# Retimed gathers, turns and operand sums, a seven-slot weight ring for the late pieces, relocated staging and rest tiles, and the dense term folded into the last top-layer entry as a split fp32r product

A Trainium2 kernel in raw Bass, reviewed for correctness before it was run.

## The reference

~~~python
import numpy as np
import jax
import jax.numpy as jnp
def _softmax(x, axis=-1):
    return jax.nn.softmax(x, axis=axis)
def _gelu(x):
    return jax.nn.gelu(x, approximate=True)
def _silu(x):
    return jax.nn.silu(x)
def _sigmoid(x):
    return jax.nn.sigmoid(x)
def _layernorm(x, axis=-1, eps=1e-05):
    m = jnp.mean(x, axis=axis, keepdims=True)
    v = jnp.var(x, axis=axis, keepdims=True)
    return (x - m) / jnp.sqrt(v + eps)
def _scatter_add(tgt, idx, src, axis=0):
    return tgt.at[idx].add(src)
def _segment_sum(src, seg, n):
    return jax.ops.segment_sum(src, seg, n)
kernel_name = 'mk_dlrm_tower_d1_rec_r8_a2825f'
def setup_inputs(seed: int=0):
    np.random.seed(seed)
    _w = jnp.asarray
    def _rec_inputs():
        import jax
        import jax.numpy as jnp
        _tk = jax.random.key(seed)
        dense_ctx = jax.random.normal(jax.random.fold_in(_tk, 190), (512, 16), jnp.float32)
        ids = jnp.stack([jax.random.randint(jax.random.fold_in(_tk, 200 + f), (512,), 0, v, jnp.int32) for f, v in enumerate([1250, 1250, 1250, 1250, 1000, 12500, 1250, 1000])], axis=1)
        tbl_0 = 0.05 * jax.random.normal(jax.random.fold_in(_tk, 500 + 0), (1250, 1024), jnp.float32)
        tbl_1 = 0.05 * jax.random.normal(jax.random.fold_in(_tk, 500 + 1), (1250, 1024), jnp.float32)
        tbl_2 = 0.05 * jax.random.normal(jax.random.fold_in(_tk, 500 + 2), (1250, 1024), jnp.float32)
        tbl_3 = 0.05 * jax.random.normal(jax.random.fold_in(_tk, 500 + 3), (1250, 1024), jnp.float32)
        tbl_4 = 0.05 * jax.random.normal(jax.random.fold_in(_tk, 500 + 4), (1000, 1024), jnp.float32)
        tbl_5 = 0.05 * jax.random.normal(jax.random.fold_in(_tk, 500 + 5), (12500, 1024), jnp.float32)
        tbl_6 = 0.05 * jax.random.normal(jax.random.fold_in(_tk, 500 + 6), (1250, 1024), jnp.float32)
        tbl_7 = 0.05 * jax.random.normal(jax.random.fold_in(_tk, 500 + 7), (1000, 1024), jnp.float32)
        _rk = jax.random.fold_in(_tk, 7)
        W_top1 = 0.0310087 * jax.random.normal(jax.random.fold_in(_tk, 801), (1040, 512), jnp.float32)
        W_top2 = 0.0441942 * jax.random.normal(jax.random.fold_in(_tk, 802), (512, 256), jnp.float32)
        W_top3 = 0.0625 * jax.random.normal(jax.random.fold_in(_tk, 803), (256, 1), jnp.float32)
        b_top1 = jnp.zeros((512,), jnp.float32)
        b_top2 = jnp.zeros((256,), jnp.float32)
        return (dense_ctx, ids, tbl_0, tbl_1, tbl_2, tbl_3, tbl_4, tbl_5, tbl_6, tbl_7, W_top1, b_top1, W_top2, b_top2, W_top3)
    dense_ctx, ids, tbl_0, tbl_1, tbl_2, tbl_3, tbl_4, tbl_5, tbl_6, tbl_7, W_top1, b_top1, W_top2, b_top2, W_top3 = _rec_inputs()
    def _L0_rec_setup():
        import jax, jax.numpy as jnp
        import numpy as np
        B, F, H = (1024, 8, 1024)
        def _linear_params(key, fan_in, fan_out):
            kw, kb = jax.random.split(key)
            w = jax.random.normal(kw, (fan_in, fan_out), dtype=jnp.float32) * 0.02
            b = jax.random.normal(kb, (fan_out,), dtype=jnp.float32) * 0.02
            return (w, b)
        key = jax.random.key(seed)
        ks = jax.random.split(key, 7)
        field_vectors = jax.random.normal(ks[0], (B, F, H), dtype=jnp.float32)
        Wn1, bn1 = _linear_params(ks[1], H, H)
        Wn2, bn2 = _linear_params(ks[2], H, H)
        Wa1, ba1 = _linear_params(ks[3], 2 * H, H)
        Wa2, ba2 = _linear_params(ks[4], H, H)
        Wo1, bo1 = _linear_params(ks[5], 2 * H, H)
        Wo2, bo2 = _linear_params(ks[6], H, H)
        not_idx = jnp.array([2, 3], dtype=jnp.int64)
        and_pairs = jnp.array([[0, 1], [2, 3]], dtype=jnp.int64)
        or_pairs = jnp.array([[4, 5]], dtype=jnp.int64)
        return {'field_vectors': field_vectors, 'Wn1': Wn1, 'bn1': bn1, 'Wn2': Wn2, 'bn2': bn2, 'Wa1': Wa1, 'ba1': ba1, 'Wa2': Wa2, 'ba2': ba2, 'Wo1': Wo1, 'bo1': bo1, 'Wo2': Wo2, 'bo2': bo2, 'not_idx': not_idx, 'and_pairs': and_pairs, 'or_pairs': or_pairs}
    _L0_rec_all = _L0_rec_setup()
    _L0_rec_in = {k: v for k, v in _L0_rec_all.items() if k in ('Wn1', 'bn1', 'Wn2', 'bn2', 'Wa1', 'ba1', 'Wa2', 'ba2', 'Wo1', 'bo1', 'Wo2', 'bo2', 'not_idx', 'and_pairs', 'or_pairs')}
    del _L0_rec_all
    return {'dense_ctx': dense_ctx, 'ids': ids, 'tbl_0': tbl_0, 'tbl_1': tbl_1, 'tbl_2': tbl_2, 'tbl_3': tbl_3, 'tbl_4': tbl_4, 'tbl_5': tbl_5, 'tbl_6': tbl_6, 'tbl_7': tbl_7, 'W_top1': W_top1, 'b_top1': b_top1, 'W_top2': W_top2, 'b_top2': b_top2, 'W_top3': W_top3, 'L0_rec_Wn1': _L0_rec_in['Wn1'], 'L0_rec_bn1': _L0_rec_in['bn1'], 'L0_rec_Wn2': _L0_rec_in['Wn2'], 'L0_rec_bn2': _L0_rec_in['bn2'], 'L0_rec_Wa1': _L0_rec_in['Wa1'], 'L0_rec_ba1': _L0_rec_in['ba1'], 'L0_rec_Wa2': _L0_rec_in['Wa2'], 'L0_rec_ba2': _L0_rec_in['ba2'], 'L0_rec_Wo1': _L0_rec_in['Wo1'], 'L0_rec_bo1': _L0_rec_in['bo1'], 'L0_rec_Wo2': _L0_rec_in['Wo2'], 'L0_rec_bo2': _L0_rec_in['bo2'], 'L0_rec_not_idx': _L0_rec_in['not_idx'], 'L0_rec_and_pairs': _L0_rec_in['and_pairs'], 'L0_rec_or_pairs': _L0_rec_in['or_pairs']}
def reference(dense_ctx, ids, tbl_0, tbl_1, tbl_2, tbl_3, tbl_4, tbl_5, tbl_6, tbl_7, W_top1, b_top1, W_top2, b_top2, W_top3, L0_rec_Wn1, L0_rec_bn1, L0_rec_Wn2, L0_rec_bn2, L0_rec_Wa1, L0_rec_ba1, L0_rec_Wa2, L0_rec_ba2, L0_rec_Wo1, L0_rec_bo1, L0_rec_Wo2, L0_rec_bo2, L0_rec_not_idx, L0_rec_and_pairs, L0_rec_or_pairs):
    import jax
    import jax.numpy as jnp
    def _L0_rec_ref(field_vectors, Wn1, bn1, Wn2, bn2, Wa1, ba1, Wa2, ba2, Wo1, bo1, Wo2, bo2, not_idx, and_pairs, or_pairs):
        import jax, jax.numpy as jnp
        import numpy as np
        B, F, H = (1024, 8, 1024)
        def _linear_params(key, fan_in, fan_out):
            kw, kb = jax.random.split(key)
            w = jax.random.normal(kw, (fan_in, fan_out), dtype=jnp.float32) * 0.02
            b = jax.random.normal(kb, (fan_out,), dtype=jnp.float32) * 0.02
            return (w, b)
        num_fields = field_vectors.shape[1]
        x_not = jnp.take(field_vectors, not_idx, axis=1)
        t = jnp.tanh(jax.nn.relu(x_not @ Wn1 + bn1) @ Wn2 + bn2)
        iv = field_vectors.at[:, not_idx, :].set(t)
        def pair_fuse(pairs, W1, b1, W2, b2):
            v = jnp.concatenate([jnp.take(iv, pairs[:, 0], axis=1), jnp.take(iv, pairs[:, 1], axis=1)], axis=-1)
            return jax.nn.relu(v @ W1 + b1) @ W2 + b2
        and_out = pair_fuse(and_pairs, Wa1, ba1, Wa2, ba2)
        or_out = pair_fuse(or_pairs, Wo1, bo1, Wo2, bo2)
        processed = jnp.zeros((num_fields,), dtype=field_vectors.dtype).at[and_pairs.reshape(-1)].set(1.0).at[or_pairs.reshape(-1)].set(1.0)
        remaining = 1.0 - processed
        sum_res = and_out.sum(axis=1) + or_out.sum(axis=1) + jnp.einsum('bfh,f->bh', iv, remaining)
        count = and_pairs.shape[0] + or_pairs.shape[0] + remaining.sum()
        return sum_res / count
    e = jnp.stack([tbl_0[ids[:, 0]], tbl_1[ids[:, 1]], tbl_2[ids[:, 2]], tbl_3[ids[:, 3]], tbl_4[ids[:, 4]], tbl_5[ids[:, 5]], tbl_6[ids[:, 6]], tbl_7[ids[:, 7]]], axis=1)
    z = _L0_rec_ref(e, L0_rec_Wn1, L0_rec_bn1, L0_rec_Wn2, L0_rec_bn2, L0_rec_Wa1, L0_rec_ba1, L0_rec_Wa2, L0_rec_ba2, L0_rec_Wo1, L0_rec_bo1, L0_rec_Wo2, L0_rec_bo2, L0_rec_not_idx, L0_rec_and_pairs, L0_rec_or_pairs)
    z = z.reshape(z.shape[0], -1)
    h = jnp.concatenate([z, dense_ctx], axis=1)
    h = jnp.maximum(h @ W_top1 + b_top1, 0.0)
    h = jnp.maximum(h @ W_top2 + b_top2, 0.0)
    y = h @ W_top3
    return y
_drawn_inputs = setup_inputs
def setup_inputs(seed=0):
    import zlib
    import numpy as np
    out = dict(_drawn_inputs(seed))
    spreads = {'b_top1': (0.0, 0.1), 'b_top2': (0.0, 0.1)}
    factors = {'tbl_0': 4.332,
     'tbl_1': 4.528,
     'tbl_2': 8.0,
     'tbl_3': 8.0,
     'tbl_4': 4.766,
     'tbl_5': 4.729,
     'L0_rec_Wn1': 8.0,
     'L0_rec_bn1': 8.0,
     'L0_rec_Wn2': 8.0,
     'L0_rec_bn2': 8.0,
     'L0_rec_Wa1': 2.948,
     'L0_rec_ba1': 3.815,
     'L0_rec_Wo1': 3.554,
     'L0_rec_bo1': 7.943,
     'L0_rec_Wo2': 2.855}
    for name, (base, spread) in spreads.items():
        noise = np.random.default_rng([zlib.crc32(name.encode()), seed]).standard_normal(out[name].shape)
        drawn = base * np.exp(spread * noise) if base else spread * noise
        out[name] = jnp.asarray(drawn.astype(out[name].dtype))
    for name, factor in factors.items():
        out[name] = (out[name] * factor).astype(out[name].dtype)
    return out
~~~

## The kernel before

This version passed the check below.

Parts that the change does not touch are left out, as marked.

~~~python
from contextlib import ExitStack
import concourse.bass as bass
from concourse import mybir
FP32 = mybir.dt.float32
FP32R = mybir.dt.float32r
INT32 = mybir.dt.int32
ALU = mybir.AluOpType
ACT = mybir.ActivationFunctionType
AX = mybir.AxisListType
P = 128
B = 512
F = 8
H = 1024
KT = H // P
Q = 4
QC = H // Q
GROUPS = B // 32
BT = B // P
D1, D2, DENSE = 512, 256, 16
TOP1_PIECES = D1 // P
SLOTS = 8
PAIR_SLOTS = SLOTS - 2
SLOT_BUF = [0, 1, 4, 5, 6, 7, 6, 7]
T0_BUF, T1_BUF = 0, 1
ROW_BUF, SETUP_BUF = 2, 7
V_BUF, Z_BUF, TOP_BUF, LAST_BUF = 4, 5, 6, 7
BN1, BN2, BA1, BO1, BA2, BO2, BT1, BT2, W3 = 0, 8, 16, 24, 32, 40, 48, 52, 54
COLS = 56
C_ROW4, C_ROW, C_FIELD, C_BUF = 0, 8, 16, 24
CONSTS = 32
I_TILE, I_PICK, I_GROUP = 0, BT * F, BT * F + SLOTS
INTS = I_GROUP + GROUPS * F
P1, P2, Q5, Q6, Q7, P4, Q3 = range(7)
BANK_A, BANK_B = 4, 0
def bank_of(m):
    return (m + 4) % 8
STAGE_ENTRY = [0, 7, 14]
STAGE_HALVES = [1, 1, 2]
OZ, TOP = 28, 36
ENTRIES = 38
QUARTERS_OF = [4] * OZ + [8] * (TOP - OZ) + [4] * 2
FIRST = [sum(QUARTERS_OF[:e]) for e in range(ENTRIES + 1)]
QUARTERS = FIRST[ENTRIES]
PIECES = QUARTERS // 2 + 1
DENSE_K = 8 * KT + TOP1_PIECES
# ... lines 46 to 53 left out
def last_half(e):
    return half_of(e) == STAGE_HALVES[stage_of(e)] - 1
def entry_of(s, j, half=0):
    return STAGE_ENTRY[s] + j * STAGE_HALVES[s] + half
def matrix_of(e):
    if e >= OZ:
        return 4 + (e - OZ) // 2
    return stage_of(e) + half_of(e)
LOADED = {P1: (0, 0), P2: (1, 0), Q7: (0, 1), Q3: (1, 1)}
ADDED = {Q5: (0, 1), Q6: (1, 1), Q7: (1, 1), P4: (1, 0)}
R_SLOT = 4
R_PIECES = [2 * e + h for s in range(3) for j in (P2, Q7, Q3) for half in range(STAGE_HALVES[s])
            for e in [entry_of(s, j, half)] for h in range(2)]
def raw_slot(n):
    if n >= 2 * OZ:
        return n % 4
    if n in R_PIECES:
        return R_SLOT + R_PIECES.index(n) % 3
    s, half = stage_of(n // 2), half_of(n // 2)
    return 2 * (half if s == 2 else s) + n % 2
RAW_LOADED, W_SUMMED = {}, {}
_loads, _sums = [0] * 7, [0] * 7
for _n in range(PIECES):
    _j, _slot = product_of(_n // 2) if _n < 2 * OZ else None, raw_slot(_n)
    if _j is None or _j in LOADED:
        _loads[_slot] += 16
    RAW_LOADED[_n] = _loads[_slot]
    if _j in ADDED:
        _sums[_slot] += 16
        W_SUMMED[_n] = _sums[_slot]
def x_done(e, kk):
    return 4 * e + 2 * kk + 2 if e < 2 else 8 + 2 * (e - 2) + kk + 1
P1_KEPT, Q6_KEPT, Q7_KEPT, STAGE_KEPT = 0, 4, 8, 12
C11_EV, C22_EV, C12_EV, STAGE_EV = 0, 4, 8, 12
S1, S3, S2, S4 = range(4)
SUMS_AT = {
    (0, S1, 0): (3, 5), (0, S3, 0): (4, 6), (0, S2, 0): (7, 8), (0, S4, 0): (12, 16),
    (1, S1, 0): (29, 30), (1, S3, 0): (31, 31), (1, S2, 0): (33, 35), (1, S4, 0): (39, 43),
    (2, S1, 0): (65, 67), (2, S1, 1): (68, 71), (2, S3, 0): (72, 74), (2, S2, 0): (75, 76),
    (2, S3, 1): (76, 77), (2, S2, 1): (79, 80), (2, S4, 0): (81, 82), (2, S4, 1): (83, 84),
}
SUMS = sorted((t, key, i) for key, at in SUMS_AT.items() for i, t in enumerate(at))
SUM_COUNT = {(*key, i): n + 1 for n, (t, key, i) in enumerate(SUMS)}
SPLIT_AT = {1: (3, 3), 2: (2, 3), TOP - 1: (3, 5), TOP: (0, 1)}
TURNS_AT = {1: (3, 3, 5, 5), 2: (11, 15, 19, 20), 3: (23, 24, 27, 34), 4: (37, 40, 45, 47),
            5: (55, 57, 59, 61), 6: (95, 97, 99, 101), 7: (109, 111, 113, 115)}
def sum_done(s, which, half, kk):
    return max(SUM_COUNT[s, which, half, i] for i in range(2)) if s == 0 else SUM_COUNT[s, which, half, kk]
def dlrm_tower(nc, table, ints, weights, cols, consts, identity, dense_t, w_dense, out, zero_row):
    table_quarters = table.rearrange("v (q c) -> (v q) c", q=Q)
    with ExitStack() as ctx:
        def sb(name, shape, dt):
            return ctx.enter_context(nc.sbuf_tensor(name, shape, dt))
        def sem(name):
            return ctx.enter_context(nc.semaphore(name))
        XR = sb("XR", [P, 8, KT, B], FP32)
        XO = sb("XO", [P, 8, 2, B], FP32R)
        WO = sb("WO", [P, 2, 2, 1024], FP32R)
        WR = sb("WR", [P, 7, 1024], FP32)
# ... lines 113 to 121 left out
        PS = ctx.enter_context(nc.psum_tensor("PS", [P, KT, B], FP32))
        XO_f = XO[:, :, :, :].rearrange("p k s b -> p k s b")
        WO_t = WO[:, :, :, :].rearrange("p r s (m k c) -> p r s m k c", m=2, k=4)
        def flat(buf):
            return XR[:, buf, :, :].rearrange("p k b -> p (k b)")
        setup_f = flat(SETUP_BUF)
# ... lines 128 to 141 left out
        both = scratch(2 * PAIR_SLOTS * F)
        sel = scratch(2 * PAIR_SLOTS)
        buf_f = scratch(PAIR_SLOTS)
        buf_d = scratch(PAIR_SLOTS)
        wt_prod = scratch(2 * F)
        wt = scratch(2)
        same = scratch(1)
        cnt = scratch(1)
        prods = scratch((SLOTS - 1) * GROUPS * F)
        Vf = flat(V_BUF)
        Lf = flat(LAST_BUF)
        dense_sb = Lf[0:DENSE, 0:B]
        w_dense_sb = Lf[0:DENSE, B:B + D1]
        h2 = [Lf[:, 2 * B + B * k:3 * B + B * k] for k in range(D2 // P)]
        y_sb = Lf[0:1, 4 * B:5 * B]
        ints_in, consts_in, ident_in_done, cols_in, dense_in, out_done = (
            sem(n) for n in ("ints_in", "consts_in", "ident_in", "cols_in", "dense_in", "out_done"))
        chain = sem("chain")
        rows0_ready, rows1_ready, ident_ready, setup_done = (
            sem(n) for n in ("rows0_ready", "rows1_ready", "ident_ready", "setup_done"))
        x0_in = [sem(f"x0_in{b}") for b in range(BT)]
        x0_turned, x0_raw = sem("x0_turned"), sem("x0_raw")
# ... lines 164 to 166 left out
        x_hi, x_lo = sem("x_hi"), sem("x_lo")
        quarter = sem("quarter")
        field_in = {(s, h): sem(f"field_in{s}_{h}") for s in range(1, SLOTS) for h in range(2)}
        turned = sem("turned")
        sums = sem("sums")
        kept, dve_ev, pair_sums = sem("kept"), sem("dve_ev"), sem("pair_sums")
        c_out = {c: sem(f"{c}_out") for c in ("C11", "C12", "C21", "C22")}
        or_out, zr_ready, z_out = sem("or_out"), sem("zr_ready"), sem("z_out")
        rest_in = [sem(f"rest_in{b}") for b in range(BT)]
        rest_used = sem("rest_used")
        top1_out, top_hi, top_lo = sem("top1_out"), sem("top_hi"), sem("top_lo")
        top2_done, h2_ready, y_done, y_ready = (sem(n) for n in ("top2_done", "h2_ready", "y_done", "y_ready"))
        def turned_count(slot, h):
            return 4 * (slot - 1) + 2 * h + 2
        def staging(slot, h):
            if slot in (6, 7):
                return flat(4 + h)[:, 0:8 * QC]
            if slot == 5:
                return flat(2 + h)[:, 0:8 * QC]
            return flat({1: 4, 2: 5, 3: 6, 4: 7}[slot])[:, 8 * QC * h:8 * QC * (h + 1)]
        def source(e, kk, regs):
            k = 2 * kk
            if e < OZ:
                s, j, half = stage_of(e), product_of(e), half_of(e)
                if s == 2 and j in (P1, P2, P4):
                    slot = (2 if j in (P1, P2) else 4) + half
# ... lines 193 to 212 left out
        BIAS = [BN1, BN2, BA1]
        FUNC = [ACT.Relu, ACT.Tanh, ACT.Relu]
# ... lines 215 to 235 left out
        def _(sp):
            sp.dma_start(int_in, ints).then_inc(ints_in, 16)
            def load(n):
                slot = raw_slot(n)
                sp.dma_start(raw_piece(slot), quadrant_rows(*block_rows(n))).then_inc(raw_in[slot], 16)
            def load_after(n, split):
                sp.wait_ge(w_lo, split + 1)
                load(n)
            load(0)
            load(1)
            for b in range(BT):
                sp.wait_ge(x0_in[b], 16)
            load(2)
            load(3)
            load(8)
            load(14)
            load(15)
            for n, split in ((9, 2), (12, 3), (13, 8), (16, 9), (28, 10), (29, 11), (17, 12), (22, 13), (23, 16),
                             (26, 17), (27, 22), (32, 23), (30, 24), (31, 25), (33, 26), (34, 27), (35, 32), (44, 33),
                             (45, 34), (46, 35), (47, 44), (52, 45), (53, 46), (54, 47), (56, 48), (57, 49), (58, 50),
                             (59, 51), (55, 52)):
                load_after(n, split)
            for n in range(60, PIECES - 1):
                load_after(n, n - 4)
            sp.wait_ge(x_lo, x_done(OZ + 3, 1))
            sp.dma_start(dense_sb, dense_t).then_inc(dense_in, 16)
            sp.dma_start(w_dense_sb, w_dense).then_inc(dense_in, 16)
            last = PIECES - 1
            sp.wait_ge(w_lo, last - 3)
            sp.dma_start(WR[:, raw_slot(last), :],
                         weights[DENSE_K:DENSE_K + 1, :, :].rearrange("o p c -> p (o c)"))\
                .then_inc(raw_in[raw_slot(last)], 16)
            sp.wait_ge(y_ready, 1)
            sp.dma_start(out.rearrange("b o -> o b"), y_sb).then_inc(out_done, 16)
            sp.wait_ge(out_done, 16)
        @block.gpsimd
        def _(pool):
            pool.wait_ge(rows0_ready, 1)
            for b in range(BT):
                pool.indirect_dma_start(flat(ROW_BUF)[:, H * b:H * (b + 1)], None, table,
                                        bass.IndirectOffsetOnAxis(ap=rows0[:, b:b + 1], axis=0)).then_inc(x0_in[b], 16)
            def gather_half(slot, h):
                to = staging(slot, h)
                for g in range(8):
                    pool.indirect_dma_start(
                        to[:, QC * g:QC * (g + 1)], None, table_quarters,
                        bass.IndirectOffsetOnAxis(ap=rows[:, slot - 1, 8 * h + g:8 * h + g + 1], axis=0),
                    ).then_inc(field_in[slot, h], 16)
            def add_quadrant(n, split):
                e, h, slot = n // 2, n % 2, raw_slot(n)
                kh, mh = ADDED[product_of(e)]
                if split is None:
                    pool.wait_ge(raw_in[slot], RAW_LOADED[n])
                else:
                    pool.wait_ge(w_lo, split + 1)
                pool.dma_start(raw_piece(slot), quadrant_rows(8 * matrix_of(e) + 4 * mh + 2 * h, kh),
                               accum_op=ALU.add).then_inc(w_sum[slot], 16)
            def add_piece(s, j, h, half=0):
                e = entry_of(s, j, half)
                before = None if j == Q7 else entry_of(s, {Q5: P1, Q6: Q5, P4: Q6}[j], half)
                add_quadrant(2 * e + h, None if before is None else 2 * before + h)
            pool.wait_ge(rows1_ready, 1)
            gather_half(1, 0)
            add_piece(0, Q5, 0)
            add_piece(0, Q5, 1)
            gather_half(1, 1)
            pool.wait_ge(setup_done, 1)
            add_piece(0, Q7, 0)
            add_piece(0, Q6, 0)
            add_piece(0, Q7, 1)
            add_piece(0, Q6, 1)
            for h in range(2):
                gather_half(2, h)
                add_piece(0, P4, h)
            for h in range(2):
                gather_half(3, h)
            for j in (Q5, Q6):
                for h in range(2):
                    add_piece(1, j, h)
            for h in range(2):
                gather_half(4, h)
                add_piece(1, Q7, h)
            for h in range(2):
                add_piece(1, P4, h)
            pool.wait_ge(sums, sum_done(1, S4, 0, 1))
            pool.wait_ge(x_lo, x_done(entry_of(1, Q7), 1))
            for h in range(2):
                gather_half(5, h)
            for j in (Q5, Q6, Q7, P4):
                for half in range(2):
                    for h in range(2):
                        add_piece(2, j, h, half)
            for slot in (6, 7):
                for h in range(2):
                    if slot == 6:
                        pool.wait_ge(x_lo, x_done(entry_of(2, Q6, h), 1))
                        pool.wait_ge(sums, sum_done(2, S4, h, 1))
                    else:
                        pool.wait_ge(turned, turned_count(6, h))
                    gather_half(slot, h)
            pool.wait_ge(turned, turned_count(7, 0))
            pool.wait_ge(x_lo, x_done(entry_of(2, Q3, 0), 1))
            for f in range(F):
                for b in range(BT):
                    if f:
                        pool.wait_ge(rest_in[b], 16 * f)
                    pool.indirect_dma_start(
                        Vf[:, H * b:H * (b + 1)], None, table,
                        bass.IndirectOffsetOnAxis(ap=rows_rest[:, b, f:f + 1], axis=0),
                        compute_op=ALU.add if f else ALU.bypass,
                    ).then_inc(rest_in[b], 16)
        @block.scalar
        def _(act):
            act.dma_start(cst, consts).then_inc(consts_in, 16)
            act.dma_start(ident_in, identity).then_inc(ident_in_done, 16)
            act.dma_start(col[:, :], cols).then_inc(cols_in, 16)
            def split_w(n):
# ... lines 353 to 357 left out
                if n >= 2:
                    act.wait_ge(quarter, 2 * n - 2)
                nc.scalar.activation(WO[:, n % 2, 0, :], WR[:, slot, :], ACT.Copy).then_inc(w_hi, 1)
            def split_x(e, kk):
                act.wait_ge(quarter, FIRST[e - 1])
                s1 = 4 * (e % 2) + 2 * kk
                scale = 1.0
                if e < OZ:
                    s, j, half = stage_of(e), product_of(e), half_of(e)
                    if j in (Q5, Q6, Q7, Q3):
                        act.wait_ge(sums, sum_done(s, {Q5: S1, Q6: S2, Q7: S3, Q3: S4}[j], half, kk))
                    elif s == 0:
                        act.wait_ge(turned, turned_count(1, 1))
                    elif s == 1:
                        act.wait_ge(c_out[{P1: "C21", P2: "C22", P4: "C12"}[j]], 2 * kk + 2)
                    else:
                        for c in ("C11", "C21") if j == P1 else ("C12", "C22"):
                            act.wait_ge(c_out[c], 8)
                        act.wait_ge(turned, turned_count((4 if j == P4 else 2) + half, 1))
                    if j in (Q6, Q7):
                        scale = -1.0
                elif e < OZ + 4:
                    act.wait_ge(turned, turned_count(6 + (e - OZ) // 2, 1))
                elif e < OZ + 6:
                    act.wait_ge(pair_sums, 4 * (e % 2) + 2 * kk + 2)
                elif e < TOP:
                    act.wait_ge(or_out, 4 * (e % 2) + 2 * kk + 2)
                else:
                    act.wait_ge(z_out, 4 * (e % 2) + 2 * kk + 2)
                nc.scalar.activation(XO[:, s1:s1 + 2, 0, :], source(e, kk, regs), ACT.Copy, scale=scale)\
                    .then_inc(x_hi, 1)
# ... lines 389 to 397 left out
            def evacuate(t):
                e = max(i for i in range(ENTRIES) if FIRST[i] <= t)
                m = t - FIRST[e]
                if e < OZ:
# ... lines 402 to 404 left out
                    if j in (P1, Q6, Q7):
                        which, n = {P1: ("C11", P1_KEPT), Q6: ("C12", Q6_KEPT), Q7: ("C22", Q7_KEPT)}[j]
                        act.wait_ge(quarter, t + 1)
                        if e == 0:
                            act.wait_ge(x0_turned, KT)
                        elif s == 2 and j == P1:
                            act.wait_ge(turned, turned_count(5, 0))
                        nc.scalar.activation(place(s, which, m), PS[:, BANK_A + m, :], ACT.Copy).then_inc(kept, 1)
                    elif j == P4:
                        act.wait_ge(quarter, t + 1)
                        if s == 2:
                            act.wait_ge(turned, turned_count(5, 1))
                        nc.scalar.activation(place(s, "C21", m), PS[:, BANK_A + m, :], FUNC[s],
                                             bias=bias_of(s, "C21", m)).then_inc(c_out["C21"], 1)
                    elif j == Q3:
                        activate(s, "C12", C12_EV, m)
                elif e == OZ + 3:
                    act.wait_ge(quarter, t + 1)
                    if m == 0:
                        act.wait_ge(pair_sums, KT)
                    nc.scalar.activation(XR[:, 3, m, :], PS[:, bank_of(m), :], ACT.Relu,
                                         bias=col[:, BO1 + m:BO1 + m + 1])\
                        .then_inc(or_out, 1)
                elif e == TOP + 1:
                    act.wait_ge(quarter, t + 1)
                    nc.scalar.activation(XR[:, TOP_BUF, m, :], PS[:, bank_of(m), :], ACT.Relu,
                                         bias=col[:, BT1 + m:BT1 + m + 1])\
                        .then_inc(top1_out, 1)
                    act.wait_ge(top1_out, m + 1)
                    nc.scalar.activation(XO[:, m, 0, :], XR[:, TOP_BUF, m, :], ACT.Copy).then_inc(top_hi, 1)
            split_w(0)
            split_w(1)
            for half in range(2):
                for k in range(4 * half, 4 * half + 4):
                    act.wait_ge(x0_turned, k + 1)
                    nc.scalar.activation(XO[:, k, 0, :], PS[:, k % 4, :], ACT.Copy).then_inc(x_hi, 1)
                for k in range(4 * half, 4 * half + 4):
                    act.wait_ge(x_lo, k + 1)
                    nc.scalar.activation(XR[:, 0, k, :], PS[:, k % 4, :], ACT.Copy).then_inc(x0_raw, 1)
            act.wait_ge(cols_in, 16)
            regs = {}
            for e in range(ENTRIES):
                n_q = QUARTERS_OF[e]
                split_at = SPLIT_AT.get(e, (1, 2))
                for m in range(n_q):
                    t = FIRST[e] + m
                    if t and t % 2 == 0:
                        split_w(t // 2 + 1)
                    for kk in range(2):
                        if m == split_at[kk] and 2 <= e + 1 < ENTRIES:
                            split_x(e + 1, kk)
                    if t:
                        evacuate(t - 1)
                    if t > 2:
                        activate_later(t - 3)
                    if t == 24:
# ... lines 461 to 467 left out
            act.wait_ge(y_done, 1)
            nc.scalar.activation(y_sb, PS[0:1, 2, :], ACT.Copy).then_inc(y_ready, 1)
        @block.vector
        def _(dve):
            links = [0]
            def link(ins):
                links[0] += 1
                ins.then_inc(chain, 1)
                dve.wait_ge(chain, links[0])
            V_ = nc.vector
            gf = "p (g f) -> p g f"
# ... lines 479 to 481 left out
            row_bf = row_t.rearrange(gf, f=F)
            dve.wait_ge(ints_in, 16)
            dve.wait_ge(consts_in, 16)
            V_.tensor_tensor(hot_sf, int_in[:, I_PICK:I_PICK + SLOTS].unsqueeze(2).broadcast_to([P, SLOTS, F]),
                             cst[:, C_FIELD:C_FIELD + F].unsqueeze(1).broadcast_to([P, SLOTS, F]), ALU.is_equal)
# ... lines 487 to 492 left out
            link(V_.scalar_tensor_tensor(out=row4_gf, in0=int_in[:, I_GROUP:I_GROUP + GROUPS * F].rearrange(gf, f=F),
                                         scalar=float(Q), in1=cst[:, C_ROW4:C_ROW4 + F].unsqueeze(1)
                                         .broadcast_to([P, GROUPS, F]), op0=ALU.mult, op1=ALU.add))
            def slot_rows(first, n):
                for s in range(first, first + n):
                    last = V_.tensor_tensor(prods[:, (s - 1) * GROUPS * F:s * GROUPS * F].rearrange(gf, f=F), row4_gf,
# ... lines 499 to 504 left out
            slot_rows(1, 1).then_inc(rows1_ready, 1)
            dve.wait_ge(ident_in_done, 16)
            V_.tensor_copy(ident[:, :], ident_in).then_inc(ident_ready, 1)
            V_.tensor_reduce(in_pair, hot[:, 2 * F:].rearrange("p (s f) -> p f s", f=F), AX.X, ALU.max)
# ... lines 509 to 511 left out
            def split_w(n):
                dve.wait_ge(w_hi, n + 1)
                V_.tensor_tensor(WO[:, n % 2, 1, :], WR[:, raw_slot(n), :], WO[:, n % 2, 0, :].bitcast(FP32),
                                 ALU.subtract).then_inc(w_lo, 1)
            slot_rows(2, 6)
            split_w(0)
# ... lines 518 to 574 left out
            def operand_sum(s, which, half, i):
                def made(w, part):
                    dve.wait_ge(sums, SUM_COUNT[s, w, half, part])
                if s == 0:
                    sl = slice(256 * i, 256 * i + 256)
                    a11, a12, a21, a22 = (XR[:, b, k:k + 4, sl] for b in (0, 1) for k in (0, 4))
                    s1, s3, s2, s4 = XR[:, 2, 4:8, sl], a21, a11, a12
                    if which == S1:
                        dve.wait_ge(turned, turned_count(1, i))
                    elif which == S3:
                        dve.wait_ge(x0_raw, 4)
                    elif which == S4:
                        dve.wait_ge(x0_raw, KT)
                else:
                    k = 2 * i
                    lo, hi = slice(k, k + 2), slice(4 + k, 6 + k)
                    if s == 1:
                        a11, a12, a21, a22 = XR[:, 3, lo, :], XR[:, 3, hi, :], XR[:, 2, lo, :], XR[:, 2, hi, :]
                        s1, s3, s2, s4 = XR[:, 1, hi, :], a21, a11, a12
                        if which == S1:
                            for c in ("C11", "C12"):
                                dve.wait_ge(c_out[c], 2 * i + 2)
                    else:
                        a11, a12, a21, a22 = (of_slot(slot + half, k0) for slot in (2, 4) for k0 in (k, 4 + k))
                        s1, s3 = XR[:, 2 + half, hi, :], XR[:, 6 + half, lo, :]
                        s2, s4 = XR[:, 4 + half, lo, :], XR[:, 4 + half, hi, :]
                        if which == S1:
                            for c in ("C11", "C12", "C21", "C22"):
                                dve.wait_ge(c_out[c], 8)
                            dve.wait_ge(turned, turned_count(4 + half, 1))
                if which == S3:
                    made(S1, i)
# ... lines 607 to 613 left out
                else:
                    out, one, two = s1, a21, a22
                V_.tensor_tensor(out, one, two, ALU.subtract).then_inc(sums, 1)
            def combine(t, products):
                e = max(i for i in range(ENTRIES) if FIRST[i] <= t)
# ... lines 619 to 622 left out
                to, n, op = {P2: ("C11", P1_KEPT, ALU.add), Q7: ("C22", Q7_KEPT, ALU.subtract),
                             Q3: ("C12", Q6_KEPT, ALU.subtract)}[j]
                dve.wait_ge(kept, STAGE_KEPT * s + n + m + 1)
                if j != Q7:
                    dve.wait_ge(quarter, t + 1)
                V_.tensor_tensor(place(s, to, m), PS[:, BANK_B + m, :], place(s, to, m), op).then_inc(dve_ev, 1)
            def evacuate(t):
                e = max(i for i in range(ENTRIES) if FIRST[i] <= t)
# ... lines 631 to 633 left out
                if e == TOP - 1:
                    dve.wait_ge(quarter, t + 1)
                    V_.scalar_tensor_tensor(out=XR[:, Z_BUF, m, :], in0=PS[:, bank_of(m), :], scalar=inv[:, 0:1],
                                            in1=XR[:, 0, m, :], op0=ALU.mult, op1=ALU.add).then_inc(z_out, 1)
                elif e == TOP + 1:
                    dve.wait_ge(top_hi, m + 1)
                    V_.tensor_tensor(XO[:, m, 1, :], XR[:, TOP_BUF, m, :], XO[:, m, 0, :].bitcast(FP32), ALU.subtract)\
                        .then_inc(top_lo, 1)
            def pair_sum(t):
# ... lines 643 to 646 left out
                c, other = ("C11", "C21") if product_of(e) == P4 else ("C12", "C22")
                for which in (c, other):
                    dve.wait_ge(c_out[which], 8 + m + 1)
                V_.tensor_tensor(place(2, c, m), place(2, c, m), place(2, other, m), ALU.add).then_inc(pair_sums, 1)
            regs = {}
            for e in range(ENTRIES):
                split_at = SPLIT_AT.get(e, (1, 2))
                for m in range(QUARTERS_OF[e]):
                    t = FIRST[e] + m
                    if t:
                        evacuate(t - 1)
                        combine(t - 1, (Q3,))
                    if t > 1:
                        combine(t - 2, (P2, Q7))
                    if t and t % 2 == 0:
                        split_w(t // 2 + 1)
                    for kk in range(2):
                        if m == split_at[kk] and 2 <= e + 1 < ENTRIES:
                            split_x(e + 1, kk)
# ... lines 666 to 671 left out
                    for at, key, i in SUMS:
                        if at == t:
                            operand_sum(*key, i)
                    if t == 24:
                        regs.update(pair_regs(dve, range(2, SLOTS)))
                    if FIRST[OZ + 4] <= t < FIRST[OZ + 4] + 8:
                        k = t - FIRST[OZ + 4]
                        if k == 0:
                            dve.wait_ge(x_lo, x_done(OZ + 3, 1))
                        V_.tensor_scalar(XR[:, 0, k, :], XR[:, 0, k, :], wti[:, 0:1], final_bias[:, k:k + 1],
                                         ALU.mult, ALU.add).then_inc(zr_ready, 1)
                        dve.wait_ge(zr_ready, 2 * k + 1)
                        V_.scalar_tensor_tensor(out=XR[:, 0, k, :], in0=XR[:, 1, k, :], scalar=wti[:, 1:2],
                                                in1=XR[:, 0, k, :], op0=ALU.mult, op1=ALU.add).then_inc(zr_ready, 1)
            evacuate(QUARTERS - 1)
        @block.tensor
        def _(pe):
            def product(bank, slot, i, x0, first, last, before_k=None):
                for k in range(4):
                    if before_k is not None:
                        before_k(k)
                    for n, (ws, xs) in enumerate(((0, 0), (0, 1), (1, 0))):
                        mm = nc.tensor.matmul(PS[:, bank, :], WO_t[:, slot, ws, i, k, :], XO[:, x0 + k, xs, :],
                                              start=first and k == 0 and n == 0, stop=last and k == 3 and n == 2,
                                              skip_group_check=True)
                return mm
            def entry(e, first, last, bank_free):
                for m in range(QUARTERS_OF[e]):
                    t = FIRST[e] + m
                    if t % 2 == 0:
                        pe.wait_ge(w_lo, t // 2 + 1)
                    if first:
                        bank_free(m)
                    product(bank_of(m), t // 2 % 2, t % 2, 4 * (e % 2), first, last,
                            (lambda k: k % 2 or pe.wait_ge(x_lo, x_done(e, k // 2))) if m == 0 else None)\
                        .then_inc(quarter, 1)
            pe.wait_ge(ident_ready, 1)
            def turn_x0(b, k):
                tile = flat(ROW_BUF)[:, H * b:H * (b + 1)].rearrange("p (c k) -> p k c", k=KT)
                return nc.tensor.transpose(PS[:, k % 4, P * b:P * (b + 1)], tile[:, k, :], ident[:, :].bitcast(FP32))
            for b in range(BT):
                pe.wait_ge(x0_in[b], 16)
                for k in range(4):
                    turn = turn_x0(b, k)
                    if b == BT - 1:
                        turn.then_inc(x0_turned, 1)
            for e in range(OZ):
                s, j, half = stage_of(e), product_of(e), half_of(e)
                def bank_ready(m, s=s, j=j):
                    if j == P1 and s:
                        pe.wait_ge(c_out["C21"], 4 * (s - 1) + m + 1)
                    elif j == P2 and s == 0:
                        pe.wait_ge(x0_raw, 4 + m + 1)
                    elif j == P2:
                        pe.wait_ge(dve_ev, STAGE_EV * (s - 1) + C12_EV + m + 1)
                    elif j == Q5:
                        pe.wait_ge(dve_ev, STAGE_EV * s + C11_EV + m + 1)
                    elif j == Q6:
                        pe.wait_ge(kept, STAGE_KEPT * s + P1_KEPT + m + 1)
                    elif j == Q7:
                        pe.wait_ge(kept, STAGE_KEPT * s + Q6_KEPT + m + 1)
                    elif j == P4:
                        pe.wait_ge(kept, STAGE_KEPT * s + Q7_KEPT + m + 1)
                    elif j == Q3:
                        pe.wait_ge(dve_ev, STAGE_EV * s + C22_EV + m + 1)
                fresh = j in (P1, P2, Q5) and half == 0
                x0, bank0 = 4 * (e % 2), BANK_B if j in (P2, Q5, Q3) else BANK_A
                for m in range(4):
                    t = FIRST[e] + m
                    if t % 2 == 0:
                        pe.wait_ge(w_lo, t // 2 + 1)
                    if half == 0:
                        bank_ready(m)
                    def x_there(k, e=e):
                        if e < 2:
                            pe.wait_ge(x_lo, 4 * e + k + 1)
                        elif k % 2 == 0:
                            pe.wait_ge(x_lo, x_done(e, k // 2))
                    product(bank0 + m, t // 2 % 2, t % 2, x0, fresh, last_half(e), x_there if m == 0 else None)\
                        .then_inc(quarter, 1)
                    if t == 0:
                        for k in range(4, KT):
                            pe.wait_ge(x0_raw, k - 3)
                            for b in range(BT):
                                turn = turn_x0(b, k)
                            turn.then_inc(x0_turned, 1)
            def or_free(m):
                if m < 4:
                    pe.wait_ge(c_out["C21"], 8 + m + 1)
                else:
                    pe.wait_ge(dve_ev, 2 * STAGE_EV + C12_EV + m - 4 + 1)
            def no_wait(m):
                pass
            def z_free(m):
                pe.wait_ge(or_out, m + 1)
            entry(OZ, True, False, or_free)
            for e in (OZ + 1, OZ + 2, OZ + 3):
                entry(e, False, e == OZ + 3, no_wait)
            entry(OZ + 4, True, False, z_free)
            entry(OZ + 5, False, False, no_wait)
            for b in range(BT):
                pe.wait_ge(rest_in[b], 16 * F)
            for m in range(KT):
                for b in range(BT):
                    tile = Vf[:, H * b:H * (b + 1)].rearrange("p (c k) -> p k c", k=KT)
                    nc.tensor.matmul(PS[:, bank_of(m), P * b:P * (b + 1)], tile[:, m, :], ident[:, :].bitcast(FP32),
                                     start=False, stop=False, skip_group_check=True)
            for e in (OZ + 6, OZ + 7):
                entry(e, False, e == OZ + 7, no_wait)
            pe.wait_ge(dense_in, 32)
            for m in range(TOP1_PIECES):
                pe.wait_ge(z_out, m + 1)
                nc.tensor.matmul(PS[:, bank_of(m), :], w_dense_sb[:, P * m:P * (m + 1)], dense_sb, start=True, stop=False,
                                 skip_group_check=True)
            entry(TOP, False, False, no_wait)
            entry(TOP + 1, False, True, no_wait)
            last = PIECES - 1
            pe.wait_ge(w_lo, last + 1)
            w2 = WO[:, last % 2, :, :].rearrange("p s (k m c) -> p s k m c", k=D1 // P, m=D2 // P)
            for k in range(D1 // P):
                pe.wait_ge(top_lo, k + 1)
                for m in range(D2 // P):
                    for n, (ws, xs) in enumerate(((0, 0), (0, 1), (1, 0))):
                        mm = nc.tensor.matmul(PS[:, m, :], w2[:, ws, k, m, :], XO[:, k, xs, :],
                                              start=k == 0 and n == 0, stop=k == D1 // P - 1 and n == 2)
                    if k == D1 // P - 1:
                        mm.then_inc(top2_done, 1)
            for k in range(D2 // P):
                pe.wait_ge(h2_ready, k + 1)
                mm = nc.tensor.matmul(PS[0:1, 2, :], col[:, W3 + k:W3 + k + 1], h2[k],
                                      start=k == 0, stop=k == D2 // P - 1)
            mm.then_inc(y_done, 1)
def kernel(**inputs):
    import numpy as np
# ... lines 806 to 810 left out
    zero_row = int(starts[-1])
    def cut(w, m_tiles=KT):
        return w.reshape(P, KT, P, m_tiles).transpose(3, 0, 1, 2).reshape(m_tiles, P, KT * P)
    wa1, wo1 = a["L0_rec_Wa1"], a["L0_rec_Wo1"]
# ... lines 815 to 829 left out
    arrays = {
        "table": np.concatenate([*tables, np.zeros((1, H), np.float32)]),
        "ints": np.concatenate([by_tile, np.broadcast_to(picks, (P, SLOTS)), np.tile(by_group, (Q, 1))], axis=1),
# ... lines 833 to 841 left out
    for name, x in arrays.items():
        arrays[name] = x = np.ascontiguousarray(x)
        args.append(nc.dram_tensor(name, x.shape, mybir.dt.from_np(x.dtype), kind="ExternalInput").ap())
    out = nc.dram_tensor("out", (B, 1), FP32, kind="ExternalOutput").ap()
# ... lines 846 to 849 left out
~~~

## The change

The change aims to shorten stalls. Late weight pieces rotate through all seven `WR` slots instead of four. Gathers for slots 2, 4 and 6 are issued earlier, into staging areas that are already free, and the DVE turns and operand sums are rescheduled to match. The "rest" rows move into the upper halves of buffers 4 and 5, so their gather need not wait for slot 7's staging. The 16-row fp32 dense matmul becomes one fp32r matmul over 96 partitions (hi·hi, lo·hi, hi·lo in three 32-row groups), accumulated at the end of entry `TOP + 1`.

~~~diff
--- before.py
+++ after.py
@@ -16,8 +16,9 @@
 QC = H // Q
 GROUPS = B // 32
 BT = B // P
 D1, D2, DENSE = 512, 256, 16
+DG = 32
 TOP1_PIECES = D1 // P
 SLOTS = 8
 PAIR_SLOTS = SLOTS - 2
 SLOT_BUF = [0, 1, 4, 5, 6, 7, 6, 7]
@@ -65,9 +66,9 @@
 R_PIECES = [2 * e + h for s in range(3) for j in (P2, Q7, Q3) for half in range(STAGE_HALVES[s])
             for e in [entry_of(s, j, half)] for h in range(2)]
 def raw_slot(n):
     if n >= 2 * OZ:
-        return n % 4
+        return (n - 2 * OZ) % 7
     if n in R_PIECES:
         return R_SLOT + R_PIECES.index(n) % 3
     s, half = stage_of(n // 2), half_of(n // 2)
     return 2 * (half if s == 2 else s) + n % 2
@@ -86,18 +87,18 @@
 P1_KEPT, Q6_KEPT, Q7_KEPT, STAGE_KEPT = 0, 4, 8, 12
 C11_EV, C22_EV, C12_EV, STAGE_EV = 0, 4, 8, 12
 S1, S3, S2, S4 = range(4)
 SUMS_AT = {
-    (0, S1, 0): (3, 5), (0, S3, 0): (4, 6), (0, S2, 0): (7, 8), (0, S4, 0): (12, 16),
-    (1, S1, 0): (29, 30), (1, S3, 0): (31, 31), (1, S2, 0): (33, 35), (1, S4, 0): (39, 43),
+    (0, S1, 0): (2, 5), (0, S3, 0): (3, 7), (0, S2, 0): (8, 9), (0, S4, 0): (12, 13),
+    (1, S1, 0): (29, 30), (1, S3, 0): (31, 31), (1, S2, 0): (33, 35), (1, S4, 0): (37, 39),
     (2, S1, 0): (65, 67), (2, S1, 1): (68, 71), (2, S3, 0): (72, 74), (2, S2, 0): (75, 76),
     (2, S3, 1): (76, 77), (2, S2, 1): (79, 80), (2, S4, 0): (81, 82), (2, S4, 1): (83, 84),
 }
 SUMS = sorted((t, key, i) for key, at in SUMS_AT.items() for i, t in enumerate(at))
 SUM_COUNT = {(*key, i): n + 1 for n, (t, key, i) in enumerate(SUMS)}
 SPLIT_AT = {1: (3, 3), 2: (2, 3), TOP - 1: (3, 5), TOP: (0, 1)}
-TURNS_AT = {1: (3, 3, 5, 5), 2: (11, 15, 19, 20), 3: (23, 24, 27, 34), 4: (37, 40, 45, 47),
-            5: (55, 57, 59, 61), 6: (95, 97, 99, 101), 7: (109, 111, 113, 115)}
+TURNS_AT = {1: (1, 1, 5, 5), 2: (15, 16, 19, 23), 3: (24, 27, 28, 32), 4: (36, 40, 43, 44),
+            5: (52, 55, 56, 59), 6: (95, 99, 103, 107), 7: (111, 112, 117, 119)}
 def sum_done(s, which, half, kk):
     return max(SUM_COUNT[s, which, half, i] for i in range(2)) if s == 0 else SUM_COUNT[s, which, half, kk]
 def dlrm_tower(nc, table, ints, weights, cols, consts, identity, dense_t, w_dense, out, zero_row):
     table_quarters = table.rearrange("v (q c) -> (v q) c", q=Q)
@@ -147,12 +148,14 @@
         wt = scratch(2)
         same = scratch(1)
         cnt = scratch(1)
         prods = scratch((SLOTS - 1) * GROUPS * F)
-        Vf = flat(V_BUF)
+        def rest_tile(b):
+            k = 4 + 2 * (b % 2)
+            return XR[:, V_BUF + b // 2, k:k + 2, :].rearrange("p k b -> p (k b)")
         Lf = flat(LAST_BUF)
-        dense_sb = Lf[0:DENSE, 0:B]
-        w_dense_sb = Lf[0:DENSE, B:B + D1]
+        dense_raw = Lf[0:3 * DG, 0:B + D1]
+        dense_x, dense_w = XO[0:3 * DG, 3, 0, :], XO[0:3 * DG, 3, 1, :]
         h2 = [Lf[:, 2 * B + B * k:3 * B + B * k] for k in range(D2 // P)]
         y_sb = Lf[0:1, 4 * B:5 * B]
         ints_in, consts_in, ident_in_done, cols_in, dense_in, out_done = (
             sem(n) for n in ("ints_in", "consts_in", "ident_in", "cols_in", "dense_in", "out_done"))
@@ -172,16 +175,16 @@
         kept, dve_ev, pair_sums = sem("kept"), sem("dve_ev"), sem("pair_sums")
         c_out = {c: sem(f"{c}_out") for c in ("C11", "C12", "C21", "C22")}
         or_out, zr_ready, z_out = sem("or_out"), sem("zr_ready"), sem("z_out")
         rest_in = [sem(f"rest_in{b}") for b in range(BT)]
-        rest_used = sem("rest_used")
+        dense_zero, dense_hi, dense_lo = sem("dense_zero"), sem("dense_hi"), sem("dense_lo")
         top1_out, top_hi, top_lo = sem("top1_out"), sem("top_hi"), sem("top_lo")
         top2_done, h2_ready, y_done, y_ready = (sem(n) for n in ("top2_done", "h2_ready", "y_done", "y_ready"))
         def turned_count(slot, h):
             return 4 * (slot - 1) + 2 * h + 2
         def staging(slot, h):
             if slot in (6, 7):
-                return flat(4 + h)[:, 0:8 * QC]
+                return flat({(6, 0): 3, (6, 1): 4, (7, 0): 5, (7, 1): 4}[slot, h])[:, 0:8 * QC]
             if slot == 5:
                 return flat(2 + h)[:, 0:8 * QC]
             return flat({1: 4, 2: 5, 3: 6, 4: 7}[slot])[:, 8 * QC * h:8 * QC * (h + 1)]
         def source(e, kk, regs):
@@ -252,17 +255,19 @@
             load(15)
             for n, split in ((9, 2), (12, 3), (13, 8), (16, 9), (28, 10), (29, 11), (17, 12), (22, 13), (23, 16),
                              (26, 17), (27, 22), (32, 23), (30, 24), (31, 25), (33, 26), (34, 27), (35, 32), (44, 33),
                              (45, 34), (46, 35), (47, 44), (52, 45), (53, 46), (54, 47), (56, 48), (57, 49), (58, 50),
-                             (59, 51), (55, 52)):
+                             (59, 51), (55, 52), (60, 53), (61, 54), (62, 55)):
                 load_after(n, split)
-            for n in range(60, PIECES - 1):
-                load_after(n, n - 4)
+            for n in range(63, PIECES - 1):
+                load_after(n, n - 7)
             sp.wait_ge(x_lo, x_done(OZ + 3, 1))
-            sp.dma_start(dense_sb, dense_t).then_inc(dense_in, 16)
-            sp.dma_start(w_dense_sb, w_dense).then_inc(dense_in, 16)
+            sp.wait_ge(dense_zero, 1)
+            for i in range(3):
+                sp.dma_start(dense_raw[DG * i:DG * i + DENSE, 0:B], dense_t).then_inc(dense_in, 16)
+                sp.dma_start(dense_raw[DG * i:DG * i + DENSE, B:], w_dense).then_inc(dense_in, 16)
             last = PIECES - 1
-            sp.wait_ge(w_lo, last - 3)
+            sp.wait_ge(w_lo, last - 6)
             sp.dma_start(WR[:, raw_slot(last), :],
                          weights[DENSE_K:DENSE_K + 1, :, :].rearrange("o p c -> p (o c)"))\
                 .then_inc(raw_in[raw_slot(last)], 16)
             sp.wait_ge(y_ready, 1)
@@ -273,11 +278,11 @@
             pool.wait_ge(rows0_ready, 1)
             for b in range(BT):
                 pool.indirect_dma_start(flat(ROW_BUF)[:, H * b:H * (b + 1)], None, table,
                                         bass.IndirectOffsetOnAxis(ap=rows0[:, b:b + 1], axis=0)).then_inc(x0_in[b], 16)
-            def gather_half(slot, h):
+            def gather_half(slot, h, groups=range(8)):
                 to = staging(slot, h)
-                for g in range(8):
+                for g in groups:
                     pool.indirect_dma_start(
                         to[:, QC * g:QC * (g + 1)], None, table_quarters,
                         bass.IndirectOffsetOnAxis(ap=rows[:, slot - 1, 8 * h + g:8 * h + g + 1], axis=0),
                     ).then_inc(field_in[slot, h], 16)
@@ -299,49 +304,56 @@
             add_piece(0, Q5, 0)
             add_piece(0, Q5, 1)
             gather_half(1, 1)
             pool.wait_ge(setup_done, 1)
+            add_piece(0, Q6, 0)
+            gather_half(2, 0, range(4))
+            add_piece(0, Q6, 1)
             add_piece(0, Q7, 0)
-            add_piece(0, Q6, 0)
             add_piece(0, Q7, 1)
-            add_piece(0, Q6, 1)
+            gather_half(2, 0, range(4, 8))
+            gather_half(2, 1)
             for h in range(2):
-                gather_half(2, h)
                 add_piece(0, P4, h)
             for h in range(2):
                 gather_half(3, h)
-            for j in (Q5, Q6):
-                for h in range(2):
-                    add_piece(1, j, h)
+            gather_half(4, 0)
             for h in range(2):
-                gather_half(4, h)
+                add_piece(1, Q5, h)
+            gather_half(4, 1)
+            for h in range(2):
+                add_piece(1, Q6, h)
                 add_piece(1, Q7, h)
             for h in range(2):
                 add_piece(1, P4, h)
             pool.wait_ge(sums, sum_done(1, S4, 0, 1))
             pool.wait_ge(x_lo, x_done(entry_of(1, Q7), 1))
             for h in range(2):
                 gather_half(5, h)
-            for j in (Q5, Q6, Q7, P4):
+            for half in range(2):
+                for h in range(2):
+                    add_piece(2, Q5, h, half)
+            pool.wait_ge(turned, turned_count(5, 1))
+            gather_half(6, 0)
+            for j in (Q6, Q7, P4):
                 for half in range(2):
                     for h in range(2):
                         add_piece(2, j, h, half)
-            for slot in (6, 7):
-                for h in range(2):
-                    if slot == 6:
-                        pool.wait_ge(x_lo, x_done(entry_of(2, Q6, h), 1))
-                        pool.wait_ge(sums, sum_done(2, S4, h, 1))
-                    else:
-                        pool.wait_ge(turned, turned_count(6, h))
-                    gather_half(slot, h)
-            pool.wait_ge(turned, turned_count(7, 0))
-            pool.wait_ge(x_lo, x_done(entry_of(2, Q3, 0), 1))
+            pool.wait_ge(x_lo, x_done(entry_of(2, Q6, 0), 1))
+            pool.wait_ge(sums, sum_done(2, S4, 0, 1))
+            gather_half(6, 1)
+            pool.wait_ge(x_lo, x_done(entry_of(2, Q6, 1), 1))
+            pool.wait_ge(sums, sum_done(2, S4, 1, 1))
+            gather_half(7, 0)
+            pool.wait_ge(turned, turned_count(6, 1))
+            gather_half(7, 1)
+            pool.wait_ge(x_lo, x_done(entry_of(2, Q3, 1), 1))
             for f in range(F):
                 for b in range(BT):
                     if f:
                         pool.wait_ge(rest_in[b], 16 * f)
                     pool.indirect_dma_start(
-                        Vf[:, H * b:H * (b + 1)], None, table,
+                        rest_tile(b), None, table,
                         bass.IndirectOffsetOnAxis(ap=rows_rest[:, b, f:f + 1], axis=0),
                         compute_op=ALU.add if f else ALU.bypass,
                     ).then_inc(rest_in[b], 16)
         @block.scalar
@@ -412,9 +424,9 @@
                         nc.scalar.activation(place(s, which, m), PS[:, BANK_A + m, :], ACT.Copy).then_inc(kept, 1)
                     elif j == P4:
                         act.wait_ge(quarter, t + 1)
                         if s == 2:
-                            act.wait_ge(turned, turned_count(5, 1))
+                            act.wait_ge(turned, turned_count(6, 0))
                         nc.scalar.activation(place(s, "C21", m), PS[:, BANK_A + m, :], FUNC[s],
                                              bias=bias_of(s, "C21", m)).then_inc(c_out["C21"], 1)
                     elif j == Q3:
                         activate(s, "C12", C12_EV, m)
@@ -447,8 +459,13 @@
                 n_q = QUARTERS_OF[e]
                 split_at = SPLIT_AT.get(e, (1, 2))
                 for m in range(n_q):
                     t = FIRST[e] + m
+                    if t == FIRST[TOP + 1]:
+                        act.wait_ge(dense_in, 16 * 6)
+                        act.wait_ge(quarter, t)
+                        for i, to in enumerate((dense_x, dense_w)):
+                            nc.scalar.activation(to, dense_raw[:, B * i:B * (i + 1)], ACT.Copy).then_inc(dense_hi, 1)
                     if t and t % 2 == 0:
                         split_w(t // 2 + 1)
                     for kk in range(2):
                         if m == split_at[kk] and 2 <= e + 1 < ENTRIES:
@@ -652,8 +669,14 @@
             for e in range(ENTRIES):
                 split_at = SPLIT_AT.get(e, (1, 2))
                 for m in range(QUARTERS_OF[e]):
                     t = FIRST[e] + m
+                    if t == FIRST[TOP + 1]:
+                        for i, to in enumerate((dense_x, dense_w)):
+                            lo = slice(DG * (i + 1), DG * (i + 2))
+                            dve.wait_ge(dense_hi, i + 1)
+                            V_.tensor_tensor(to[lo, :], dense_raw[lo, B * i:B * (i + 1)], to[lo, :].bitcast(FP32),
+                                             ALU.subtract).then_inc(dense_lo, 1)
                     if t:
                         evacuate(t - 1)
                         combine(t - 1, (Q3,))
                     if t > 1:
@@ -677,8 +700,9 @@
                     if FIRST[OZ + 4] <= t < FIRST[OZ + 4] + 8:
                         k = t - FIRST[OZ + 4]
                         if k == 0:
                             dve.wait_ge(x_lo, x_done(OZ + 3, 1))
+                            V_.memset(dense_raw, 0.0).then_inc(dense_zero, 1)
                         V_.tensor_scalar(XR[:, 0, k, :], XR[:, 0, k, :], wti[:, 0:1], final_bias[:, k:k + 1],
                                          ALU.mult, ALU.add).then_inc(zr_ready, 1)
                         dve.wait_ge(zr_ready, 2 * k + 1)
                         V_.scalar_tensor_tensor(out=XR[:, 0, k, :], in0=XR[:, 1, k, :], scalar=wti[:, 1:2],
@@ -694,18 +718,25 @@
                         mm = nc.tensor.matmul(PS[:, bank, :], WO_t[:, slot, ws, i, k, :], XO[:, x0 + k, xs, :],
                                               start=first and k == 0 and n == 0, stop=last and k == 3 and n == 2,
                                               skip_group_check=True)
                 return mm
-            def entry(e, first, last, bank_free):
+            def dense_part(m):
+                if m == 0:
+                    pe.wait_ge(dense_lo, 2)
+                return nc.tensor.matmul(PS[:, bank_of(m), :], dense_w[:, P * m:P * (m + 1)], dense_x,
+                                        start=False, stop=True, skip_group_check=True)
+            def entry(e, first, last, bank_free, and_then=None):
                 for m in range(QUARTERS_OF[e]):
                     t = FIRST[e] + m
                     if t % 2 == 0:
                         pe.wait_ge(w_lo, t // 2 + 1)
                     if first:
                         bank_free(m)
-                    product(bank_of(m), t // 2 % 2, t % 2, 4 * (e % 2), first, last,
-                            (lambda k: k % 2 or pe.wait_ge(x_lo, x_done(e, k // 2))) if m == 0 else None)\
-                        .then_inc(quarter, 1)
+                    mm = product(bank_of(m), t // 2 % 2, t % 2, 4 * (e % 2), first, last,
+                                 (lambda k: k % 2 or pe.wait_ge(x_lo, x_done(e, k // 2))) if m == 0 else None)
+                    if and_then is not None:
+                        mm = and_then(m)
+                    mm.then_inc(quarter, 1)
             pe.wait_ge(ident_ready, 1)
             def turn_x0(b, k):
                 tile = flat(ROW_BUF)[:, H * b:H * (b + 1)].rearrange("p (c k) -> p k c", k=KT)
                 return nc.tensor.transpose(PS[:, k % 4, P * b:P * (b + 1)], tile[:, k, :], ident[:, :].bitcast(FP32))
@@ -772,20 +803,15 @@
             for b in range(BT):
                 pe.wait_ge(rest_in[b], 16 * F)
             for m in range(KT):
                 for b in range(BT):
-                    tile = Vf[:, H * b:H * (b + 1)].rearrange("p (c k) -> p k c", k=KT)
+                    tile = rest_tile(b).rearrange("p (c k) -> p k c", k=KT)
                     nc.tensor.matmul(PS[:, bank_of(m), P * b:P * (b + 1)], tile[:, m, :], ident[:, :].bitcast(FP32),
                                      start=False, stop=False, skip_group_check=True)
             for e in (OZ + 6, OZ + 7):
                 entry(e, False, e == OZ + 7, no_wait)
-            pe.wait_ge(dense_in, 32)
-            for m in range(TOP1_PIECES):
-                pe.wait_ge(z_out, m + 1)
-                nc.tensor.matmul(PS[:, bank_of(m), :], w_dense_sb[:, P * m:P * (m + 1)], dense_sb, start=True, stop=False,
-                                 skip_group_check=True)
-            entry(TOP, False, False, no_wait)
-            entry(TOP + 1, False, True, no_wait)
+            entry(TOP, True, False, lambda m: pe.wait_ge(z_out, m + 1))
+            entry(TOP + 1, False, False, no_wait, dense_part)
             last = PIECES - 1
             pe.wait_ge(w_lo, last + 1)
             w2 = WO[:, last % 2, :, :].rearrange("p s (k m c) -> p s k m c", k=D1 // P, m=D2 // P)
             for k in range(D1 // P):
~~~

## The check

The check is the build for the chip, then a run in the instruction-level simulator with its race detector on. The run must end, and the outputs must be finite and agree with the reference within bounds. The ways it can end:

A. it passes
B. a data race: two accesses to the same memory (SBUF, PSUM or DRAM) that nothing orders, a PSUM bank conflict among them
C. a semaphore race: a wait that different increments can meet, or an increment or clear that is not ordered with a wait and can change what the wait sees
D. deadlock or hang: instructions wait on each other for ever, whether the build finds the cycle, the simulator stops, or the run times out
E. NaN or inf turns up in an output or on the way
F. wrong values: finite, but they differ from the reference by more than the check allows
G. a read of memory that was never written or still holds another tile's data, or an access out of bounds
H. the build refuses the kernel: no space, an operand or instruction that the hardware rules do not allow, or a check of the builder such as low-precision accumulation
I. the chip stops the program with an error

## The review, before the run

**Weight ring.** `raw_slot(n)` is now `(n - 2 * OZ) % 7`, so pieces 56–62 take slots 0–6.
- The last earlier users of slots 4, 5 and 6 are pieces 53, 54 and 55. The new pairs `(60, 53), (61, 54), (62, 55)` wait for exactly those splits.
- Slots 0–3 keep the pairs `(56, 48)` to `(59, 51)`.
- From 63 on, `load_after(n, n - 7)` names the previous user of the slot. Piece 92 is in slot 1, last used by 85, and `w_lo >= last - 6 = 86` means split 85 is done.
- `RAW_LOADED` is derived from the same function, and each slot has one load in flight.

**Pool order.** Accumulates stay ascending per slot: 4, 6, 10 in slot 0 and 5, 7, 11 in slot 1. `W_SUMMED` therefore still matches.
- Q6 waits for `w_lo` 5 and 6, which DVE reaches at t = 6 and 8. Those turns need only gathers issued earlier.
- Splitting `gather_half(2, 0)` still gives 8 × 16 increments on its semaphore.

**Sums and turns.** S1 part 0 at t = 2 overwrites half of `ROW_BUF`, which PE transposes read. `split_w(2)` comes first in that trip. It waits for `w_hi` 3, which ACT gives only after `quarter >= 2`, and PE issues those transposes before t = 1.
- Stage 0 counts become S1 1 and 3, S3 2 and 4, S2 5 and 6, S4 7 and 8. Every split comes after its sum: Q5 at 7, Q6 at 10 and 11, Q7 at 13 and 14, Q3 at 21 and 22.
- Stage 1 S4 at 37 overwrites a12, which P2 split at 29 and 30.
- Turn order is monotone. Slot 3 writes buffer 5 from t = 24, after slot 2's staging there is read at 23.

**Staging.** (6,0) reuses `XR[:, 3, 0:4]` after `turned >= 20`. ACT's P4 write of C21 there now waits for 22, reached by the turns at 95 and 99, before the first such evacuation (quarter 100, in trip 101).
- (6,1) and (7,0) replace S2 of halves 0 and 1. Each waits for that half's Q6 split and S4.
- (7,1) waits for `turned_count(6, 1)` = 24.
- `split_x(30)` at 121 needs `turned` 28, reached at 119.

**Rest tiles.** They use `XR[:, 4, 4:8]` and `XR[:, 5, 4:8]`, the S4 areas. The pool waits for `x_done(entry_of(2, Q3, 1), 1)`, which covers both halves. `Z_BUF` overlaps tiles 2 and 3, but z waits for a quarter of entry 35, which PE finishes after the rest matmuls.

**Dense path.** `memset(dense_raw)` follows `x_lo` for `OZ + 3`, the last reader of buffer 7. SP waits for `dense_zero`. Six DMAs give 96, which ACT awaits in full.
- ACT writes XO slot 3 only after `quarter >= 180`, when entry `TOP` has finished with slots 0–3.
- DVE writes lo into rows 32–63 of x and 64–95 of w, with matching start quadrants. Zeroed rows add nothing, and all 96 rows are written.
- PE waits for `dense_lo >= 2`, which also covers both ACT copies through `dense_hi`.
- `quarter` now rides on the dense matmul, so `top_hi` for m = 3 overwrites slot 3 only after `dense_part(3)`.
- There is no cycle. ACT and DVE prepare this in trip 180 without needing quarter 181. SP reaches the dense DMAs once `w_lo` is 85, around t = 166.
- `h2` starts at column 1024, clear of `dense_raw`.

**PSUM.** `entry(TOP, True, ...)` starts each bank after `z_out >= m + 1`. The dense matmul uses `start=False`, and evacuation follows it. Only the lo·lo term is dropped, as elsewhere in the kernel.

**Least trusted place.** `gather_half(4, 0)` now lands in flat(7), the setup buffer, from about t = 12 instead of about t = 36. It follows `setup_done` and `w_lo >= 8`, after DVE's preamble. The buffer indices read by `pair_regs` at t = 24 would race if they lived in that scratch. The declaration is left out, but other persistent results (`rows`, `wti`, `inv`) appear to have their own tensors.

Chances: A 0.85, B 0.06, C 0.01, D 0.02, E 0.01, F 0.02, G 0.01, H 0.02, I 0.00.

Forecast: A

## The result

The version passed the check. It also gave the right result on a Trainium2 chip.

## Why

The version passed in the simulator with the race detector on, and it gave the right result on a chip. No run with a part left out is shown, so each slip below is an argument from the code, not run.

**Weight ring.** Pieces 53, 54 and 55 are the last of the old layout in slots 4, 5 and 6. `(60, 53), (61, 54), (62, 55)` wait for exactly those splits. From 63 on, `load_after(n, n - 7)` names the previous piece of the same slot. The last piece, 92, is in slot 1 after piece 85, and `sp.wait_ge(w_lo, last - 6)` asks for 86 splits. A distance one larger, `n - 8`, would have let a load overwrite a piece that ACT and DVE had still to split.

**First operand sum.** S1 part 0 moved to t = 2 and writes columns of `XR[:, 2, 4:8]`, which PE transposes read as row tiles. In the same trip DVE first runs `split_w(2)`, which waits for `w_hi` 3. ACT gives that only after `act.wait_ge(quarter, 2 * n - 2)`, that is `quarter` 2. PE raises `quarter` to 2 after the transposes that follow t = 0. Placed at t = 1 the sum would come before `split_w(2)` and so outside this chain; whether DVE's earlier part, left out here, would order it another way cannot be read from the printed lines.

**Staging.** (6,0) now lies in `XR[:, 3, 0:4]`. The gather waits for `turned_count(5, 1)`, which is 20, so slot 5's rows there have been read. ACT's C21 evacuation now waits for `turned_count(6, 0)`, which is 22. If C21 lies there, as the moved wait suggests, the old count of 20 alone would not have covered the turns of those rows. Turns at 95 and 99 reach 22. The evacuation of quarter 100 comes in trip 101, so the wait closes no cycle.

**Rest tiles.** They occupy the S4 areas of both halves. The wait changed from half 0 to `x_done(entry_of(2, Q3, 1), 1)`, which is 60. By itself, the old wait would have covered only the area in buffer 4. `Z_BUF` overlaps tiles 2 and 3, but z is written only after a quarter of entry 35, and PE runs the rest matmuls before entries 34 and 35.

**Dense term.** Three copies of x and w lie at rows 0, 32 and 64. ACT writes hi parts into all 96 rows. DVE replaces rows 32–63 of x and 64–95 of w by lo parts, which gives hi·hi, lo·hi and hi·lo. `V_.memset(dense_raw, 0.0)` clears the 16 padding rows of each group, and SP waits for `dense_zero` before the copies. Without the memset those rows would hold old data and add false products. ACT waits for the full 96 on `dense_in`, and for `quarter` 180 before it reuses XO slot 3.

**PSUM.** `entry(TOP, True, ...)` starts each bank after `z_out >= m + 1`, and the dense matmul accumulates with `start=False`. `mm = and_then(m)` moves the `quarter` increment onto the dense matmul. Left on the product, it would have let ACT read the bank during the last accumulation, and for m = 3 overwrite `dense_x` while PE read it.

**Not settled.** `gather_half(4, 0)` now writes buffer 7 from about t = 12. In the version before, the wait for `w_lo` 20 put it after the register reads at t = 24; that order is gone. The clean run says that nothing still needed was overwritten, but the printed lines do not show where `pair_regs` reads. Nothing shown measures the time gained.

## On a chip

The chip run agreed, but one right result does not rule out an order that held only by the timing of that run, for instance among the many indirect gathers and accumulating DMAs. The Trainium skill's page "DMA: Bandwidth & Descriptors" states that only the full semaphore count shows a DMA's data has landed and that an accumulate can lose a write made beside it. The code answers with waits such as `pool.wait_ge(rest_in[b], 16 * f)` and `act.wait_ge(dense_in, 16 * 6)`.

## The review in hindsight

The forecast was right. What decided it was looking, behind the moved trip numbers, for the wait or the program order that enforces them. For S1 at t = 2 the review did not rely on timing but followed `split_w(2)`, `w_hi` 3 and `quarter` 2 back to the PE transposes. It did the same for the ring, naming 53, 54 and 55 as the previous users, and for the dense operands, where it noted that `quarter` "now rides on the dense matmul".

One small slip: "S1 part 0 at t = 2 overwrites half of `ROW_BUF`". Part 0 writes four runs of 256 columns, a quarter of the buffer; the two parts together make half. The argument does not depend on it.

The place it trusted least, the earlier gather into buffer 7, was a fair choice. It compared t = 12 with t = 36 and kept the question open instead of calling it closed. It could have said outright that the old `w_lo` 20 wait had ordered this gather after the reads at t = 24.

## What to carry to other kernels

When a change moves work earlier, list the waits the old position supplied by accident, and find for each reused buffer the wait that still orders the last reader before the new writer. When a ring changes its length, check the hand-over from the old layout piece by piece as well as the steady distance. When another matmul is appended to an accumulation, move the completion increment onto it. If it contracts over padded rows, clear the padding before the data arrives.
